# A change to a kernel

A Trainium2 kernel in raw Bass. Each change is traced through the code before it is run; then its result is given, and at the end why.

## The inputs

From the reference program:

~~~python
kernel_name = 'mk_pixart_seq_d2_seqx_r4_21d51e'
~~~

The reference program's inputs, by name, type and shape:

~~~text
x: float32 [2, 1024, 256]
cond_1024: float32 [2, 256]
ctx_1024: float32 [2, 154, 256]
mask_BxS2_ik0: int32 [2, 154]
L0_xcond_w_ada: float32 [256, 2304]
L0_xcond_b_ada: float32 [2304]
L0_xcond_w_qkv: float32 [256, 768]
L0_xcond_b_qkv: float32 [768]
L0_xcond_w_so: float32 [256, 256]
L0_xcond_b_so: float32 [256]
L0_xcond_w_q: float32 [256, 256]
L0_xcond_b_q: float32 [256]
L0_xcond_w_kv: float32 [256, 512]
L0_xcond_b_kv: float32 [512]
L0_xcond_w_co: float32 [256, 256]
L0_xcond_b_co: float32 [256]
L0_xcond_w_m1: float32 [256, 2048]
L0_xcond_b_m1: float32 [2048]
L0_xcond_w_m2: float32 [1024, 256]
L0_xcond_b_m2: float32 [256]
L1_xcond_ln1_g: float32 [256]
L1_xcond_ln1_b: float32 [256]
L1_xcond_ln3_g: float32 [256]
L1_xcond_ln3_b: float32 [256]
L1_xcond_ln2_g: float32 [256]
L1_xcond_ln2_b: float32 [256]
L1_xcond_sa_wq: float32 [256, 256]
L1_xcond_sa_bq: float32 [256]
L1_xcond_sa_wk: float32 [256, 256]
L1_xcond_sa_bk: float32 [256]
L1_xcond_sa_wv: float32 [256, 256]
L1_xcond_sa_bv: float32 [256]
L1_xcond_sa_wo: float32 [256, 256]
L1_xcond_sa_bo: float32 [256]
L1_xcond_ca_wq: float32 [256, 256]
L1_xcond_ca_bq: float32 [256]
L1_xcond_ca_wk: float32 [256, 256]
L1_xcond_ca_bk: float32 [256]
L1_xcond_ca_wv: float32 [256, 256]
L1_xcond_ca_bv: float32 [256]
L1_xcond_ca_wo: float32 [256, 256]
L1_xcond_ca_bo: float32 [256]
L1_xcond_tp_w: float32 [256, 768]
L1_xcond_tp_b: float32 [768]
L1_xcond_w1: float32 [256, 1024]
L1_xcond_b1: float32 [1024]
L1_xcond_w2: float32 [1024, 256]
L1_xcond_b2: float32 [256]
~~~

## The kernel

This version passes the check below. Parts that the changes do not touch are left out, as marked.

~~~python
from contextlib import ExitStack
import concourse.bass as bass
from concourse import mybir
F32 = mybir.dt.float32
I32 = mybir.dt.int32
ALU = mybir.AluOpType
ACT = mybir.ActivationFunctionType
AX = mybir.AxisListType
B, L, C, H, D = 2, 1024, 256, 16, 16
P = 128
TB = L // P
CK = C // P
HG, HW = 4, 32
GB = H // HG
SHIFT = 64
HID = 1024
HT = HID // P
S2 = 154
TAIL = S2 - P
TOPK = 16
SCALE = 0.25
VE = D + 1
FAR = 1e30
NPR = 8
L0, L1 = "L0_xcond_", "L1_xcond_"
COLUMNS = [(L0 + name, n) for name, n in (("b_ada", 18), ("b_q", 2), ("b_m1", 16))] + \
    [(L1 + name, n) for name, n in (("b1", 8), ("ln1_g", 2), ("ln1_b", 2), ("ln3_g", 2), ("ln3_b", 2), ("ln2_g", 2), ("ln2_b", 2))]
PADDED = ("q1", "q3", "q4", "k1", "k3", "k2", "k4")
MAX_ROW, MASK_ROW = (D, 0), (D + 1, 1)
MARKS = ("own0", "own1", "scaled0", "scaled1", "row0", "row1", "row2", "row3")
ATTENDED = (2, 3, 5, 6)
PROJECT = (1, 2, 4, 5)
ROW_TURNS = [(2, 0, 0), (2, 1, 0), (3, 0, 0), (3, 0, 1), (3, 1, 0), (3, 1, 1), (5, 0, 0), (5, 1, 0), (6, 0, 0), (6, 0, 1),
             (6, 1, 0), (6, 1, 1)]
GATE_TURNS = [(2, 0, 0), (2, 1, 0), (3, 0, 0), (3, 0, 1), (3, 1, 0), (3, 1, 1)]
OUT_TURNS = [(2, 0), (2, 1), (3, 0), (3, 1), (5, 0), (5, 1), (6, 0), (6, 1)]
STAGE_BEFORE = {(2, 0): 1, (3, 0): 2, (3, 1): 3, (5, 0): 4, (6, 0): 5, (6, 1): 6}
ATTENTION_OF = {2: 1, 3: 2, 5: 3, 6: 4}
STAGE_AFTER = {1: 2, 2: 3, 3: 5, 4: 6}
PROJECTION_OF = {1: 1, 2: 2, 3: 4, 4: 5}
ATT_OF_STAGE = {1: 1, 2: 2, 4: 3, 5: 4}
UNITS = {1: 4, 2: 2, 4: 4, 5: 2}
HAS_V = (1, 4)
S_UNITS = {1: 8, 3: 64, 4: 10}
M_UNITS = {1: 8, 3: 64, 4: 12}
PV_STEPS = {1: 2, 3: 16, 4: 2}
ROUNDS = {1: 4, 3: 32, 4: 6}
LEAD = {1: 2, 3: 4, 4: 2}
M_HEADS_4 = ((0, 2), (0, 3), (0, 0), (0, 1), (1, 2), (1, 3), (2, 2), (2, 3), (1, 0), (1, 1), (2, 0), (2, 1))
def s_tiles(a, x):
    if a != 4:
        return [2 * x, 2 * x + 1]
    return [x // 3 * 5 + i for i in ((0,), (1, 2), (3, 4))[x % 3]]
def m_head(a, i):
    return M_HEADS_4[i][1] if a == 4 else (i + 2) % 4
def attention(gi):
    return gi // 8 + 1
def batch_of(gi):
    return gi % 8 // GB
def half_heads(gi):
    return gi % GB // 2, gi % 2
RING = ("o_turn", "on_turn", "y_mm", "hat_turn", "qk", "v", "ua", "ub", "ug", "down", "ck", "cv", "ctx_turn", "mcol", "mgate", "mbv", "mtp")
def banks_of(step):
    kind = step[0]
    if kind in ("m", "m_turn", "s"):
        return (1, 2, 3, 4, 5, 6) if attention(step[1]) == 3 else (3, 4, 5, 6)
    if kind == "c_score":
        return (2, 3, 4)
    if kind == "c_turn":
        return (5,)
    if kind == "c_tail":
        return (6,)
    if kind == "o_turn":
        return (0, 1) if attention(step[1]) == 2 else (0, 1, 2)
    if kind == "down_part":
        return None if step[4] else banks_of(("y_mm",) + step[1:4])
    if kind in ("down",) or kind not in RING:
        return None
    if kind in ("ctx_turn", "ck", "cv", "mcol", "mgate", "mbv", "mtp"):
        return (0, 1, 2)
    s, b = step[1:3]
    return (0, 1) if (s, b) in ((2, 1), (3, 0), (4, 0)) else (0, 1, 2)
def attended_third(step):
    return attention(step[1]) == 3 if step[0] == "o_turn" else step[1:3] in ((3, 1), (4, 1), (5, 0))
FOLLOW_UPS = {"v": "v_copy", "ua": "ua_copy", "ub": "hid", "ug": "gelu", "on_turn": "on_copy", "y_mm": "x_sum", "hat_turn": "modulate",
           "o_turn": "o_norm", "m": "m_red", "m_turn": "m_copy", "s": "exp", "c_score": "c_exp_all", "c_turn": "c_copy", "c_tail": "c_copy",
           "cv": "cv_copy", "ctx_turn": "ctx_copy", "mcol": "mcol_add", "mgate": "mgate_add", "mbv": "mres", "mtp": "mtp_add"}
def follow_up(step):
    if step[0] == "qk":
        return ("qk_a" if step[1] == 2 or step[4] % 2 == 0 else "qk_d",) + step[1:]
    if step[0] == "ck":
        return ("ck_d" if step[1] % 2 else "ck_a", step[1])
    if step[0] == "down_part":
        return ("out_sum",) + step[1:4]
    return (FOLLOW_UPS[step[0]],) + step[1:]
class Plan:
    def __init__(self):
        self.timed, self.moved = [], []
    def at(self, time, *steps):
        self.timed.append((time, len(self.timed), steps))
    def spread(self, slots, start, end):
        for i, steps in enumerate(slots):
            self.at(start + (end - start) * i / len(slots), *steps)
    def fill(self, slots, times):
        assert len(slots) <= len(times), (len(slots), len(times))
        where = [times[i * len(times) // len(slots)] for i in range(len(slots))]
        for time, steps in zip(where, slots):
            self.at(time, *steps)
        return where
    def finish(self):
        waiting = [step for _, _, steps in sorted(self.timed, key=lambda x: x[:2]) for step in steps]
        placed, last, turn = set(), {}, {}
        self.steps, self.bank, self.before = [], {}, {}
        for step in waiting:
            if step in placed:
                continue
            banks = banks_of(step)
            if banks:
                empty = [x for x in banks if x not in last or follow_up(last[x]) in placed]
                first = banks[0] if step[0] in RING and attended_third(step) and banks[0] in empty else None
                bank = min(empty or banks, key=lambda x: turn.get(x, -1)) if first is None else first
                if not empty:
                    follow = follow_up(last[bank])
                    self.steps.append(follow)
                    placed.add(follow)
                    self.moved.append((follow, step))
                self.bank[step] = bank
                self.before[step] = last.get(bank)
                last[bank], turn[bank] = step, len(self.steps)
            self.steps.append(step)
            placed.add(step)
        assert len(self.steps) == len(waiting) == len(placed)
        self.order, self.level, counts, levels = {}, {}, {}, [0] * 8
        for step in self.steps:
            kind = "ring" if step[0] in RING else "m_ring" if step[0] in ("m", "m_turn") else "pv" if step[0] in ("pv", "c_pv") else \
                "c_turns" if step[0] in ("c_turn", "c_tail") else step[0]
            n = counts.get(kind, 0)
            counts[kind] = n + 1
            self.order[step] = n
            if step in self.bank and step[0] != "c_score":
                levels[self.bank[step]] += 1
                self.level[step] = levels[self.bank[step]]
        self.counts = counts
    def n(self, *step):
        return self.order[step]
def projection_slots(s, b, n):
    units = [("qk", s, b, n, u) for u in range(UNITS[s])]
    if s in HAS_V:
        units += [("v", s, b, n * 4 + t) for t in range(4)]
    out = [[] for _ in range(len(units) + 1)]
    for i, unit in enumerate(units):
        out[i].append(unit)
        if unit[0] == "v":
            out[i + 1].append(("v_copy",) + unit[1:])
        else:
            out[i + 1].append(("qk_a" if s == 2 or unit[4] % 2 == 0 else "qk_d",) + unit[1:])
    return out
def mlp_slots(s, b, n):
# ... lines 159 to 178 left out
    return out
def block_slots(s, b, n):
    p0, p1 = 2 * n, 2 * n + 1
    if s in ATTENDED:
        head = [[("row", s, b, p0, 0), ("row", s, b, p1, 0), ("on_turn", s, b, p0)],
                [("on_copy", s, b, p0), ("on_turn", s, b, p1)],
                [("on_copy", s, b, p1), ("y_mm", s, b, p0)],
                [("x_sum", s, b, p0), ("stats", s, b, p0), ("y_mm", s, b, p1)],
                [("x_sum", s, b, p1), ("stats", s, b, p1), ("rstd", s, b, n)]]
    else:
        head = [[("stats", s, b, p0)], [("stats", s, b, p1), ("rstd", s, b, n)]]
    head += [[("x_hat", s, b, p0), ("x_hat", s, b, p1)], [("hat_turn", s, b, n, 0), ("hat_turn", s, b, n, 1)]]
    tail = mlp_slots(s, b, n) if s in (3, 6) else projection_slots(s, b, n)
    first = [("modulate", s, b, n, k) for k in range(CK)]
    if s in (3, 6):
        first += [("row", s, b, p0, 1), ("row", s, b, p1, 1)]
    tail[0] = first + tail[0]
    return head, tail
def token_slots(s, b):
    (head0, tail0), (head1, tail1) = block_slots(s, b, 0), block_slots(s, b, 1)
    out = [[] for _ in range(len(head0) + len(tail0) + len(tail1))]
    for i, steps in enumerate(head0 + tail0):
        out[i] += steps
    for i, steps in enumerate(head1 + tail1):
        out[len(out) - len(head1) - len(tail1) + i] += steps
    return out
def gap_slots(s, b, n):
    p0, p1 = 2 * n, 2 * n + 1
    if s in ATTENDED:
        head = [[("row", s, b, p0, 0), ("row", s, b, p1, 0), ("on_turn", s, b, p0), ("on_copy", s, b, p0), ("on_turn", s, b, p1), ("on_copy", s, b, p1)],
                [("y_mm", s, b, p0), ("x_sum", s, b, p0), ("stats", s, b, p0)],
                [("y_mm", s, b, p1), ("x_sum", s, b, p1), ("stats", s, b, p1), ("rstd", s, b, n)]]
    else:
        head = [[("stats", s, b, p0), ("stats", s, b, p1), ("rstd", s, b, n)]]
    head += [[("x_hat", s, b, p0), ("x_hat", s, b, p1)],
             [x for k in range(CK) for x in (("hat_turn", s, b, n, k), ("modulate", s, b, n, k))]]
    if s == 3:
        head[-1] += [("row", s, b, p0, 1), ("row", s, b, p1, 1)]
        tail = [[("ua", s, b, n, j), ("ua_copy", s, b, n, j)] for j in range(HT)]
        tail[-1] += [("silu", s, b, n, q) for q in range(4)]
        tail += [[("ub", s, b, n, j), ("hid", s, b, n, j)] for j in range(HT)]
        for p in (p0, p1):
            tail += [[("down_part", s, b, p, 0)], [("down_part", s, b, p, 1)], [("down_part", s, b, p, 2)], [("down", s, b, p), ("out_sum", s, b, p)]]
        return head, tail
    tail = [[("qk", s, b, n, u), ("qk_a" if u % 2 == 0 else "qk_d", s, b, n, u)] for u in range(UNITS[s])]
    if s in HAS_V:
        for t in (n * 4, n * 4 + 2):
            tail.append([("v", s, b, t), ("v_copy", s, b, t), ("v", s, b, t + 1), ("v_copy", s, b, t + 1)])
    return head, tail
def joined(blocks):
    out = list(blocks[0][0])
    for i, (head, tail) in enumerate(blocks):
        tail = [list(steps) for steps in tail]
        if i + 1 < len(blocks):
            following = blocks[i + 1][0]
            at = len(tail) - len(following)
            if at < 0:
                tail += [[] for _ in range(-at)]
                at = 0
            for j, steps in enumerate(following):
                tail[at + j] += steps
        out += tail
    return out
def group_run(plan, a, start, first, then):
    rounds, lead = ROUNDS[a], LEAD[a]
    gaps = {}
    per = rounds // PV_STEPS[a]
    turn = 5 * rounds
    def time(c):
        return start + first * (min(c, turn) + lead) + then * max(c - turn, 0)
    for c in range(-lead, 9 * rounds):
        t, width = time(c), time(c + 1) - time(c)
        gs, xs = c // rounds - 1, c % rounds
        gm, xm = (c + lead) // rounds, (c + lead) % rounds
        gi_s, gi_m = (a - 1) * 8 + gs, (a - 1) * 8 + gm
        weighed = [("s", gi_s, i) for i in s_tiles(a, xs)] if gs >= 0 else []
        maxima = [("m", gi_m, i) for i in (2 * xm, 2 * xm + 1)] if gm < 8 else []
        if a != 4 and gs < 0 and c < rounds - lead:
            maxima = [("m", gi_m, i) for i in range(2 * xm, 2 * xm + 4)] if xm % 2 == 0 else []
        if a != 4 and gm > 7:
            weighed = [("s", gi_s, i) for i in range(2 * xs, 2 * xs + 4)] if xs % 2 == 0 else []
        tiles = [x for both in zip(weighed, maxima) for x in both] if len(weighed) == len(maxima) else maxima + weighed
        if tiles:
            plan.at(t, *tiles, ("scores", *tiles))
        plan.at(t + 0.3 * width, *[("m_red",) + x[1:] for x in maxima], *[("exp",) + x[1:] for x in weighed])
        if c % 2:
            gaps[c] = t + 0.6 * width
        if gm < 8 and xm == rounds - 1:
            if a == 3:
                plan.at(t + 0.5 * width, ("m_neg", gi_m))
                plan.at(time(c + 1) + 0.35 * (time(c + 2) - time(c + 1)), ("m_turn", gi_m), ("m_copy", gi_m), ("max_rows", gi_m))
            else:
                plan.at(t + 0.9 * width, ("m_turn", gi_m), ("m_copy", gi_m), ("max_rows", gi_m))
        if gs >= 0 and xs % per == per - 1:
            d = xs // per
            t1, width = time(c + 1), time(c + 2) - time(c + 1)
            plan.at(t1 + 0.4 * width, ("pv", gi_s, d))
            if (d + 1) % (PV_STEPS[a] // 2) == 0:
                half = (d + 1) // (PV_STEPS[a] // 2) - 1
                plan.at(t1 + 0.9 * width, ("o_copy", gi_s, half))
                plan.at(t1 + 1.5 * width, ("o_turn", gi_s, half))
                plan.at(t1 + 1.9 * width, ("o_norm", gi_s, half))
    return time(9 * rounds), gaps
def topk_run(plan, start, step):
    v = 0
    for b in range(B):
        for half in range(2):
            for g in range(GB):
                gi = 8 + b * GB + g
                for t in range(4 * half, 4 * half + 4):
                    plan.at(start + (v - 1.1) * step, ("c_score", gi, t, 0), ("c_score", gi, t, 1), ("c_scores", gi, t))
                    for hf in range(2):
                        t0 = start + v * step
                        plan.at(t0, ("c_top", gi, t, hf), ("c_neg", gi, t, hf))
                        plan.at(t0 + 0.5 * step, ("c_exp_all", gi, t, hf))
                        plan.at(t0 + 1.0 * step, ("c_pick", gi, t, hf))
                        v += 1
                    t1 = start + v * step
                    plan.at(t1 + 0.55 * step, ("c_tail", gi, t), ("c_turn", gi, t))
                    plan.at(t1 + 0.85 * step, ("c_copy", gi, t))
                    plan.at(t1 + 1.25 * step, ("c_pv", gi, t))
                    if t % 4 == 3:
                        plan.at(t1 + 1.6 * step, ("o_copy", gi, half))
                        plan.at(t1 + 2.0 * step, ("o_turn", gi, half))
                        plan.at(t1 + 2.4 * step, ("o_norm", gi, half))
    return start + 128 * step
def make_plan():
    plan = Plan()
    T = 0.0
    plan.at(T, ("mcol", 0), ("mcol_add", 0))
    plan.spread(token_slots(1, 0), T, T + 40)
    T = 41.0
# ... lines 311 to 316 left out
    R = 3.2
    W = ROUNDS[1] * R
# ... lines 319 to 321 left out
    end, _ = group_run(plan, 1, T, R, R)
    ctx = [[("ctx_turn", 0), ("ctx_turn", 1)], [("ctx_copy", 0), ("ctx_copy", 1)]]
    for u in range(4):
        ctx += [[("ck", u)], [("ck_d" if u % 2 else "ck_a", u)]]
    for u in range(8):
        ctx += [[("cv", u)], [("cv_copy", u)]]
    ctx.append([("stash",), ("load_w", "m1")])
    plan.spread(ctx, T + 3.3 * W, T + 5.2 * W)
    plan.spread(token_slots(2, 0), T + 6.0 * W, T + 9.4 * W)
    step = 2.6
    A2 = end + 3
    half = 32 * step
    end = topk_run(plan, A2, step)
    plan.at(A2 - 1.9, ("load_row", 1), ("load_gate", 2), ("load_out", 2), ("gate_out", 2))
    plan.spread(token_slots(2, 1), A2 + 5, A2 + 37 * step)
    plan.at(A2 + 4, ("load_gate", 3), ("load_w", "m2a"), ("gate_m2", 0))
    plan.at(A2 + half, ("load_row", 2), ("load_gate", 4), ("load_out", 3), ("gate_out", 3), ("load_gate", 5), ("load_row", 3))
    plan.at(A2 + 50 * step, ("load_w", "wb1"))
    three = [block_slots(3, 0, n) for n in range(2)]
    plan.spread(three[0][0] + three[0][1], A2 + half + 6 * step, A2 + 2 * half + 6 * step)
    plan.spread(three[1][0] + three[1][1], A2 + 2 * half + 6.1 * step, A2 + 3.5 * half)
    plan.at(A2 + 3.5 * half, ("load_row", 4), ("load_w", "m2b"), ("gate_m2", 1))
    plan.spread(token_slots(4, 0), A2 + 3.5 * half + 0.1, A2 + 4 * half - 2 * step)
    T = end + 3.5 * step
    plan.at(T, ("reload",), ("load_row", 5), ("load_out", 4))
    plan.at(T + 20, ("tails_set",))
    R0, R1 = 2.6, 1.75
    W0, W1 = ROUNDS[3] * R0, ROUNDS[3] * R1
    A3 = T + 0.1
    end, gaps = group_run(plan, 3, A3, R0, R1)
    early = [gaps[c] + 0.1 * x for c in range(-3, 28, 2) for x in range(2)] + [gaps[c] for c in range(29, 121, 2)]
    three, four = [gap_slots(3, 1, n) for n in range(2)], [gap_slots(4, 1, n) for n in range(2)]
    first, second = ([(head, tail[0:4:2]) for head, tail in four], [tail[1:4:2] + tail[4:] for _, tail in four])
    where = plan.fill(joined(three + first), early)
    plan.at(where[len(three[0][0]) + len(three[0][1]) + len(three[1][1]) - 8] + 0.1, ("load_w", "w1"), ("load_row", 6), ("load_row", 7), ("load_out", 5))
    plan.fill(second[0] + second[1], [gaps[c] for c in range(123, 158, 2)])
    where = plan.fill(joined([gap_slots(5, 0, n) for n in range(2)]), [gaps[c] for c in range(163, 256, 2)])
    plan.at(where[-1] + 0.1, ("load_row", 8), ("load_out", 6))
    R = 2.6
    W = ROUNDS[4] * R
    A4 = end + 2 - W
    end, _ = group_run(plan, 4, A4, R, R)
# ... lines 364 to 380 left out
def memory(nc, ctx):
    m = Memory()
    at = 16512
    place = {}
    def sb(name, shape, dt=F32, offset=None):
        nonlocal at
        size = 4
        for n in shape[1:]:
            size *= n
        size = (size + 31) // 32 * 32
        where = at if offset is None else offset
        if offset is None:
            at += size
        place[name] = where
        return nc.alloc_sbuf_tensor_at(name, shape, dt, offset=where)
# ... lines 396 to 408 left out
    m.stats = sb("stats", [P, 2, 6])
    m.mean_var = sb("mean_var", [P, B * TB, 2])
    m.var_eps = sb("var_eps", [P, B * TB])
    m.rstd = sb("rstd", [P, B * TB])
# ... lines 413 to 417 left out
    m.top = sb("top", [P, 2, 2, TOPK])
    m.neg2 = sb("neg2", [P, 4, 2])
# ... lines 420 to 442 left out
    m.x_hat = sb("x_hat", [P, 4, C])
# ... lines 444 to 453 left out
    slots = [sb(f"slot{i}", [P, 2, L]) for i in range(6)]
# ... lines 455 to 465 left out
    def scratch(name, shape):
        nonlocal at2
        size = 4
        for n in shape[1:]:
            size *= n
        at2 += (size + 31) // 32 * 32
        return nc.alloc_sbuf_tensor_at(name, shape, F32, offset=at2 - (size + 31) // 32 * 32)
# ... lines 473 to 479 left out
    m.bank = [ctx.enter_context(nc.psum_tensor(f"bank{i}", [P, 512], F32)) for i in range(8)]
    m.kc_dram = nc.dram_tensor("kc_dram", (P, CK * 2 * B * S2), F32).ap()
    m.vc_dram = nc.dram_tensor("vc_dram", (P, B * H * VE), F32).ap()
    m.vt_dram = nc.dram_tensor("vt_dram", (TAIL, B * H * VE), F32).ap()
    m.mask_dram = nc.dram_tensor("mask_dram", (1, B * S2), F32).ap()
    m.rows_dram = nc.dram_tensor("rows_dram", (B, 9, C), F32).ap()
    sem = lambda name: ctx.enter_context(nc.semaphore(name))
# ... lines 487 to 493 left out
    m.max_in, m.vt_in, m.kc_in, m.vc_in = [sem(f"max_in{i}") for i in range(2)], sem("vt_in"), sem("kc_in"), sem("vc_in")
    m.rows_stored, m.mask_stored, m.stashed, m.out_stored = sem("rows_stored"), sem("mask_stored"), sem("stashed"), sem("out_stored")
    m.bias_done, m.mod_done, m.rows_done, m.mask_done, m.zeroed = (sem(n) for n in ("bias_done", "mod_done", "rows_done", "mask_done", "zeroed"))
    m.recip_done, m.stats_done, m.aggr_done, m.hat_done, m.max_all, m.tails_done = (
        sem(n) for n in ("recip_done", "stats_done", "aggr_done", "hat_done", "max_all", "tails_done"))
    m.picked, m.left1_done, m.left2_done = sem("picked"), sem("left1_done"), sem("left2_done")
    m.silu_c_done, m.silu_done, m.o_copied, m.all_done = (
        sem(n) for n in ("silu_c_done", "silu_done", "o_copied", "all_done"))
    m.ident_done, m.consts, m.var_done, m.rstd_done, m.row_added, m.out_gated, m.m2_gated, m.neg_done, m.pick_done, m.mask_set, m.marked = (
        sem(n) for n in ("ident_done", "consts", "var_done", "rstd_done", "row_added", "out_gated", "m2_gated", "neg_done", "pick_done", "mask_set", "marked"))
    return m
def column_map(m):
    col, i = {}, 0
    for name, n in COLUMNS:
        col[name] = m.columns[:, i:i + n]
        i += n
    return col
class Signals:
    def __init__(self, m, plan):
        self.m, self.plan = m, plan
        self.h_order = [step[1:4] for step in plan.steps if step[0] == "hat_turn" and step[4] == 0]
        self.pair_order = [step[1:4] for step in plan.steps if step[0] == "on_turn"]
        self.h_index = {key: i for i, key in enumerate(self.h_order)}
        self.pair_index = {key: i for i, key in enumerate(self.pair_order)}
        self.s_of = [step[1:] for step in plan.steps if step[0] == "s"]
        self.o_order = [step[1:] for step in plan.steps if step[0] == "o_copy"]
    def bank(self, *step):
        return self.m.bank[self.plan.bank[step]]
    def free(self, *step):
        return self.m.free[self.plan.bank[step]]
    def freed(self, *step):
        return self.m.free[self.plan.bank[step]], self.plan.level[step]
    def emptied(self, *step):
        before = self.plan.before[step]
        if before is None:
            return []
        if before[0] == "c_score":
            v = self.plan.order[before]
            return [(self.m.left1_done, 2 * v + 2), (self.m.all_done, v + 1)]
        return [self.freed(*before)]
    def ran(self, *step):
        return self.m.p_mm, self.plan.order[step] + 1
    def pv(self, *step):
        kind = "c_pv" if attention(step[0]) == 2 else "pv"
        return self.m.pv_done, self.plan.order[(kind,) + step] + 1
    def group_end(self, gi):
        a = attention(gi)
        return self.pv(gi, TB - 1 if a == 2 else PV_STEPS[a] - 1)
    def weighed(self, gi, i):
        return self.pv(gi, i // (S_UNITS[attention(gi)] // PV_STEPS[attention(gi)]))
    def last_reader(self, key):
        s, b, n = key
        if s in HAS_V:
            return ("v", s, b, n * 4 + 3)
        if s in PROJECT:
            return ("qk", s, b, n, UNITS[s] - 1)
        return ("ub" if s == 3 else "ug", s, b, n, HT - 1)
    def normed(self, s, b, half):
        return self.freed("o_turn", (ATTENTION_OF[s] - 1) * 8 + b * GB + GB - 1, half)
    def projected(self, gi, n, units):
        s, b = PROJECTION_OF[attention(gi)], batch_of(gi)
        u = half_heads(gi)[0]
        return [self.freed("qk", s, b, n, u + 2 * x) for x in units]
    def slot_left(self, s, b, u, odd):
        g = 2 * (u % 2) + odd
        groups = {(1, 0): [], (1, 1): [], (2, 0): [0], (2, 1): [4], (4, 0): [g] + ([11] if g == 0 else []),
                  (4, 1): [[15], [15], [16], [17]][g], (5, 0): [18 + g // 2], (5, 1): [20 + g // 2]}[(s, b)]
        return [self.group_end(gi) for gi in groups]
def since(eng, signal):
    sem, value = signal
    if value > 0:
        eng.wait_ge(sem, value)
K_UNITS = [(x, mt) for x in range(2) for mt in range(CK)]
V_UNITS = [(x, b, tail) for x in range(2) for b in range(B) for tail in range(2)]
def hidden_free(g, key):
    s, b, n = key
    if n == 1:
        return [g.ran("down", s, b, 1)]
    return [{(3, 0): g.group_end(7), (3, 1): g.ran("down", 3, 0, 3), (6, 0): g.ran("down", 3, 1, 3), (6, 1): g.ran("down", 6, 0, 3)}[(s, b)]]
def padded_names(s, u):
    name = {1: ("q1", "k1"), 4: ("q3", "k3"), 5: ("q4",)}[s][u // 2]
    return PADDED.index(name), "scaled" if u < 2 else "own"
def place_of(m, s, b, n, u, odd):
    tiles = m.q_of if u < 2 else m.k_of
    return tiles[ATT_OF_STAGE[s], b, 2 * (u % 2) + odd][:, n * 512:(n + 1) * 512]
def parts_of(tile):
    kind, gi, i = tile
    at = attention(gi)
    if at == 1:
        return 4
    return min(3, TB - M_HEADS_4[i][0] * 3) if at == 4 and kind == "m" else 1
def operands(m, tile, j):
    kind, gi, i = tile
    at, b = attention(gi), batch_of(gi)
# ... lines 588 to 614 left out
    for step in plan.steps:
        kind = step[0]
        if step in plan.bank and kind not in ("m", "s", "c_score"):
# ... lines 618 to 738 left out
        elif kind in ("ua", "ub", "ug"):
# ... lines 740 to 752 left out
        elif kind in ("down_part", "down"):
# ... lines 754 to 855 left out
                    last = nc.tensor.matmul(g.bank("c_score", gi, t, hf)[:, hh * C:hh * C + S2], m.q2[b][rows, u, t * P:(t + 1) * P],
                                            m.kc[rows, u, hh, b, :], start=True, stop=True)
# ... lines 858 to 888 left out
def scalar_program(nc, act, m, plan, g, a):
# ... lines 890 to 901 left out
    def scale_shift(s, b, k):
        if s <= 3:
            return m.mod[:, (s - 1) * 4 + 2 + k, b:b + 1], m.mod[:, (s - 1) * 4 + k, b:b + 1]
        name = {4: "ln1", 5: "ln3", 6: "ln2"}[s]
        return col[L1 + name + "_g"][:, k:k + 1], col[L1 + name + "_b"][:, k:k + 1]
    for step in plan.steps:
        kind = step[0]
# ... lines 909 to 957 left out
        elif kind == "qk_a":
# ... lines 959 to 966 left out
            if s == 2:
                nc.scalar.activation(m.q2[b][:, u, n * 512:(n + 1) * 512], g.bank("qk", s, b, n, u)[:, :], ACT.Identity,
                                     bias=col[L0 + "b_q"][:, u:u + 1], scale=SCALE).then_inc(g.free("qk", s, b, n, u), 1)
            else:
                name, factor = padded_names(s, u)
                c = MARKS.index(factor + "0")
                for odd in range(2):
                    last = nc.scalar.activation(place_of(m, s, b, n, u, odd), g.bank("qk", s, b, n, u)[:, :], ACT.Identity,
                                                bias=m.padded[:, name, odd, u % 2:u % 2 + 1], scale=m.marks[:, c + odd:c + odd + 1])
                last.then_inc(g.free("qk", s, b, n, u), 1)
        elif kind == "v_copy":
            _, s, b, t = step
# ... lines 979 to 981 left out
            nc.scalar.activation(m.v[b][:, t, :, 0:D], g.bank("v", s, b, t)[:, 0:C].rearrange("p (h d) -> p h d", d=D),
                                 ACT.Copy).then_inc(g.free("v", s, b, t), 1)
        elif kind == "ua_copy":
            _, s, b, n, j = step
# ... lines 986 to 991 left out
        elif kind == "silu":
# ... lines 993 to 995 left out
            both = m.hidden[:, 2 * q:2 * q + 2, :].rearrange("p j t -> p (j t)")
            nc.scalar.activation(both, both, ACT.Silu).then_inc(m.silu_done, 1)
        elif kind == "gelu":
            _, s, b, n, j = step
# ... lines 1000 to 1014 left out
        elif kind == "o_copy":
            _, gi, half = step
            i = plan.order[step]
            act.wait_ge(*g.pv(gi, 4 * half + 3 if attention(gi) == 2 else (half + 1) * PV_STEPS[attention(gi)] // 2 - 1))
            if i >= 2:
                act.wait_ge(*g.ran("o_turn", *g.o_order[i - 2]))
            nc.scalar.activation(m.o_st[:, i % 2, :], m.bank[7][:, :], ACT.Copy).then_inc(m.o_copied, 1)
        elif kind == "c_exp_all":
            v = plan.order[step]
            act.wait_ge(m.neg_done, v + 1)
            act.wait_ge(m.left1_done, 2 * v + 2)
            if v == 0:
                act.wait_ge(*g.group_end(7))
            since(act, (m.pick_done, v - 3))
            bank = g.bank("c_score", *step[1:])
            for hh in range(2):
                last = nc.scalar.activation(m.exp_all[:, v % 4, hh, :], bank[:, hh * C:hh * C + S2], ACT.Exp, bias=m.neg2[:, v % 4, hh:hh + 1])
            last.then_inc(m.all_done, 1)
        elif kind == "c_copy":
            _, gi, t = step
            u = plan.order[step]
            act.wait_ge(m.turned, 2 * u + 2)
            if u:
                act.wait_ge(m.pv_done, plan.n("c_pv", gi, t))
            nc.scalar.activation(m.probs_t[:, HG * P:], g.bank("c_tail", gi, t)[:, 0:P], ACT.Copy).then_inc(g.free("c_tail", gi, t), 1)
            nc.scalar.activation(m.probs_t[:, 0:HG * P], g.bank("c_turn", gi, t)[:, :], ACT.Copy).then_inc(g.free("c_turn", gi, t), 1)
def vector_program(nc, dve, m, plan, g, a):
    col = column_map(m)
    ada_col = col[L0 + "b_ada"]
    nc.vector.memset(m.bank[7][:, :], 0.0).then_inc(m.zeroed, 1)
    dve.wait_ge(m.cols_in, 80)
    nc.vector.tensor_scalar(col[L0 + "b_q"], col[L0 + "b_q"], SCALE, None, ALU.mult).then_inc(m.bias_done, 1)
    queries = m.padded[:, 0:3, :, :]
    nc.vector.tensor_scalar(queries, queries, SCALE, None, ALU.mult).then_inc(m.zeroed, 1)
    dve.wait_ge(m.zeroed, 2)
    nc.vector.tensor_tensor(m.padded[:, :, :, :], m.padded[:, :, :, :], m.pad_ones[:, :, :, :], ALU.add).then_inc(m.bias_done, 1)
    def x_ready(s, b, p):
        if s == 1:
            return (m.x_in[b][p], 48 if p == 3 else 16)
        return g.freed("down_part", 3, b, p, 0) if s == 4 else g.freed("y_mm", s, b, p)
    for step in plan.steps:
        kind = step[0]
# ... lines 1057 to 1073 left out
        elif kind == "mask":
            dve.wait_ge(m.mask_in, 48)
            nc.vector.tensor_scalar(m.mask_c[:, 0, :], m.mask_i[:, 0, :], 0, None, ALU.not_equal).then_inc(m.mask_done, 1)
            nc.vector.tensor_scalar(m.mask_c[0:TAIL, 1, :], m.mask_i[0:TAIL, 1, :], 0, None, ALU.not_equal).then_inc(m.mask_done, 1)
            nc.vector.tensor_scalar(m.mrow[:, :, :], m.mrow_i[:, :, :], 0, -FAR, ALU.is_equal, ALU.mult).then_inc(m.mask_done, 1)
        elif kind == "mgate_add":
            i = step[1]
# ... lines 1081 to 1128 left out
                last = nc.vector.tensor_scalar(place_of(m, s, b, n, u, odd), g.bank("qk", s, b, n, u)[:, :], m.marks[:, c + odd:c + odd + 1],
                                               m.padded[:, name, odd, u % 2:u % 2 + 1], ALU.mult, ALU.add)
# ... lines 1131 to 1169 left out
            nc.vector.tensor_tensor(both, both, g.bank("y_mm", s, b, p)[:, :], ALU.add).then_inc(g.free("y_mm", s, b, p), 1)
# ... lines 1171 to 1204 left out
            nc.vector.tensor_tensor(both, both, g.bank("down_part", s, b, p, 0)[:, :], ALU.add).then_inc(g.free("down_part", s, b, p, 0), 1)
# ... lines 1206 to 1233 left out
        elif kind == "c_top":
# ... lines 1235 to 1245 left out
            for hh in range(2):
                dve.wait_ge(m.left1_done, 2 * v + hh + 1)
                nc.vector.max(m.top[:, v % 2, hh, 8:16], m.left1[:, v % 2, hh, :]).then_inc(m.picked, 1)
            since(dve, (m.pick_done, v - 3))
            for hh in range(2):
                dve.wait_ge(m.picked, 4 * v + hh + 3)
                nc.vector.match_replace(m.left2[:, v % 4, hh, :], m.top[:, v % 2, hh, 8:16], m.left1[:, v % 2, hh, :], -FAR).then_inc(m.left2_done, 1)
def gpsimd_program(nc, pool, m, plan, g, a):
    nc.gpsimd.memset(m.ident[:, :], 0.0).then_inc(m.ident_done, 1)
    pool.wait_ge(m.ident_done, 1)
    nc.gpsimd.affine_select(out=m.ident[:, :], in_=m.ident[:, :], compare_op=ALU.not_equal, fill=1.0, base=0, pattern=[[-1, P]],
                            channel_multiplier=1).then_inc(m.ident_done, 1)
    nc.gpsimd.memset(m.power[:, :], -0.5)
    for step in plan.steps:
        kind = step[0]
        if kind == "rstd":
            _, s, b, n = step
            t, i = b * TB + 4 * n, plan.order[step]
            pool.wait_ge(m.aggr_done, plan.n("stats", s, b, 2 * n + 1) + 1)
            nc.gpsimd.tensor_scalar(m.var_eps[:, t:t + 4], m.mean_var[:, t:t + 4, 1], 1e-6 if s <= 3 else 1e-5, None, ALU.add).then_inc(m.var_done, 1)
            pool.wait_ge(m.var_done, i + 1)
            nc.gpsimd.tensor_tensor(m.rstd[:, t:t + 4], m.var_eps[:, t:t + 4], m.power[:, :], ALU.pow).then_inc(m.rstd_done, 1)
        elif kind == "mask":
            for b in range(B):
                nc.gpsimd.memset(m.v[b][:, :, :, D:VE], 1.0).then_inc(m.consts, 1)
        elif kind == "ctx_copy" and step[1] == 0:
            pool.wait_ge(m.rows_stored, 16)
            pool.wait_ge(m.mask_stored, 16)
            nc.gpsimd.memset(m.vt[:, :, :, :], 0.0).then_inc(m.consts, 1)
            nc.gpsimd.memset(m.kt[:, :, :, :, :], 0.0).then_inc(m.consts, 1)
            nc.gpsimd.memset(m.vc[:, :, :, D:VE], 1.0).then_inc(m.mask_set, 1)
            pool.wait_ge(*g.ran("ctx_turn", CK - 1))
            nc.gpsimd.memset(m.v_tail[:, 0, :, :, D:VE], 1.0).then_inc(m.mask_set, 1)
            pool.wait_ge(m.mask_done, 2)
            for b in range(B):
                nc.gpsimd.tensor_copy(m.vc_late[:, b, :, D:VE], m.mask_c[:, 0, b:b + 1].unsqueeze(2).to_broadcast([P, H, 1])).then_inc(m.mask_set, 1)
                nc.gpsimd.tensor_copy(m.v_tail[:, 1, b, :, D:VE],
                                      m.mask_c[0:TAIL, 1, b:b + 1].unsqueeze(2).to_broadcast([TAIL, H, 1])).then_inc(m.mask_set, 1)
        elif kind == "row":
            _, s, b, p, second = step
            t, j = b * TB + 2 * p, ROW_TURNS.index((s, b, second))
            pool.wait_ge(m.row_in[j % 2], 16 * (j // 2 + 1))
            pool.wait_ge(m.hat_done, plan.n("x_hat", STAGE_BEFORE[(s, second)], b, p) + 1)
            both = m.x[:, t:t + 2, :]
            nc.gpsimd.tensor_tensor(both, both, m.res_row[:, j % 2, :].unsqueeze(1).to_broadcast([P, 2, C]), ALU.add).then_inc(m.row_added, 1)
        elif kind == "gate_out":
            j = step[1]
            s, b = OUT_TURNS[j]
            q = GATE_TURNS.index((s, b, 0))
            pool.wait_ge(m.gate_in[q % 2], 16 * (q // 2 + 1))
            pool.wait_ge(m.out_in[j % 2], 16 * (j // 2 + 1))
            w = m.w_out[:, j % 2, :, :]
            nc.gpsimd.tensor_tensor(w, w, m.gate_row[:, q % 2, :].unsqueeze(1).to_broadcast([P, CK, C]), ALU.mult).then_inc(m.out_gated, 1)
        elif kind == "gate_m2":
            b = step[1]
            q = GATE_TURNS.index((3, b, 1))
            pool.wait_ge(m.gate_in[q % 2], 16 * (q // 2 + 1))
            pool.wait_ge(m.m2_in, 16 * (b + 1))
            w = m.m2[:, :, :]
            nc.gpsimd.tensor_tensor(w, w, m.gate_row[:, q % 2, :].unsqueeze(1).to_broadcast([P, HT, C]), ALU.mult).then_inc(m.m2_gated, 1)
        elif kind == "c_neg":
            v = plan.order[step]
            pool.wait_ge(m.picked, 4 * v + 2)
            since(pool, (m.all_done, v - 3))
            nc.gpsimd.tensor_scalar(m.neg2[:, v % 4, :], m.top[:, v % 2, :, 0], -1.0, None, ALU.mult).then_inc(m.neg_done, 1)
        elif kind == "c_pick":
            _, gi, t, hf = step
            v = plan.order[step]
            u = v // 2
            pool.wait_ge(m.left2_done, 2 * v + 2)
            pool.wait_ge(m.all_done, v + 1)
            since(pool, (m.turned, 2 * (u - 1)))
            hh = slice(2 * hf, 2 * hf + 2)
            if v == 0:
                pool.wait_ge(*g.group_end(7))
                nc.gpsimd.memset(m.tails[:, :, :, :], 0.0).then_inc(m.consts, 1)
                pool.wait_ge(m.consts, 5)
            left, weights = m.left2[:, v % 4, :, :], m.exp_all[:, v % 4, :, :]
            nc.gpsimd.tensor_scalar(left, left, -FAR, None, ALU.is_equal).then_inc(m.marked, 1)
            pool.wait_ge(m.marked, v + 1)
            nc.gpsimd.tensor_tensor(m.tails[:, u % 2, hh, 0:TAIL], left[:, :, P:S2], weights[:, :, P:S2], ALU.mult)
            nc.gpsimd.tensor_tensor(m.probs[:, u % 2, hh, :], left[:, :, 0:P], weights[:, :, 0:P], ALU.mult).then_inc(m.pick_done, 1)
def sync_program(nc, sp, m, plan, g, a, out):
    kp = lambda name: a[name].rearrange("(k p) n -> p k n", p=P)
    def load_x(b, pairs):
        for p in pairs:
            t = b * TB + 2 * p
            if p < 3:
                sp.dma_start(m.x[:, t:t + 2, :], a["x"][b, SHIFT + 2 * p * P:SHIFT + (2 * p + 2) * P, :].rearrange("(t p) c -> p t c", p=P)
                             ).then_inc(m.x_in[b][p], 16)
            else:
                sp.dma_start(m.x[:, t, :], a["x"][b, SHIFT + 6 * P:SHIFT + 7 * P, :]).then_inc(m.x_in[b][p], 16)
                sp.dma_start(m.x[0:P - SHIFT, t + 1, :], a["x"][b, L - SHIFT:L, :]).then_inc(m.x_in[b][p], 16)
                sp.dma_start(m.x[P - SHIFT:P, t + 1, :], a["x"][b, 0:SHIFT, :]).then_inc(m.x_in[b][p], 16)
# ... lines 1340 to 1351 left out
    for step in plan.steps:
        kind = step[0]
# ... lines 1354 to 1467 left out
    plan = make_plan()
# ... lines 1469 to 1473 left out
            def _(sp):
                sync_program(nc, sp, m, plan, g, a, out)
            @block.gpsimd
            def _(pool):
                gpsimd_program(nc, pool, m, plan, g, a)
            @block.tensor
            def _(pe):
                pe.wait_ge(m.ident_done, 2)
                tensor_program(nc, pe, m, plan, g, a)
            @block.scalar
            def _(act):
                scalar_program(nc, act, m, plan, g, a)
            @block.vector
            def _(dve):
                vector_program(nc, dve, m, plan, g, a)
def kernel(**inputs):
# ... lines 1490 to 1514 left out
    for name, value in inputs.items():
        value = _np.ascontiguousarray(value)
        arrays["in_" + name] = value
        aps[name] = nc.dram_tensor("in_" + name, value.shape, _mybir.dt.from_np(value.dtype), kind="ExternalInput").ap()
    out = nc.dram_tensor("out_x", (B, L, C), F32, kind="ExternalOutput").ap()
# ... lines 1520 to 1523 left out
~~~

## The check

Each version is built for the chip and then run in the instruction-level simulator with its race detector on. The run must end, and the outputs must be finite and agree with the reference within bounds. A version can fail by a data race, a semaphore race, a deadlock, NaN or inf, wrong values, a read of memory that it has not written, or a refusal by the build. The simulator fills memory that was never written with NaN and refuses most reads of bytes that still belong to an earlier tile. The race detector takes semaphore waits and drains, with what follows from them, as order. Queue order serves between TensorE's matmuls and transposes, except in the row-tile case below; on another engine it does not order a compute instruction's write after an earlier compute instruction's read, whatever the distance. It also counts as data races, when nothing orders them, two engines on one PSUM bank and 32-partition quadrant, reads included; two matmuls from different row tiles of one tiling mode into one bank and quadrant; and two Pool instructions in which different Q7 cores both read or both write the same 16 partitions, the cores being counted from each operand's start partition. A wait on an engine's compute instruction covers its earlier compute instructions. Most reads of SBUF or PSUM bytes last written under another tensor's name are refused, padding included.

## Change 1, to the kernel above

~~~diff
--- before.py
+++ after.py
@@ -65,13 +65,13 @@
     if kind in ("m", "m_turn", "s"):
         return (1, 2, 3, 4, 5, 6) if attention(step[1]) == 3 else (3, 4, 5, 6)
     if kind == "c_score":
-        return (2, 3, 4)
+        return (1, 2, 3, 4)
     if kind == "c_turn":
         return (5,)
     if kind == "c_tail":
         return (6,)
     if kind == "o_turn":
-        return (0, 1) if attention(step[1]) == 2 else (0, 1, 2)
+        return (0, 6) if attention(step[1]) == 2 else (0, 1, 2)
     if kind == "down_part":
         return None if step[4] else banks_of(("y_mm",) + step[1:4])
     if kind in ("down",) or kind not in RING:
@@ -79,9 +79,10 @@
     if kind in ("ctx_turn", "ck", "cv", "mcol", "mgate", "mbv", "mtp"):
         return (0, 1, 2)
     s, b = step[1:3]
-    return (0, 1) if (s, b) in ((2, 1), (3, 0), (4, 0)) else (0, 1, 2)
-def attended_third(step):
-    return attention(step[1]) == 3 if step[0] == "o_turn" else step[1:3] in ((3, 1), (4, 1), (5, 0))
+    return (0, 6) if (s, b) in ((2, 1), (3, 0), (4, 0)) else (0, 1, 2)
+def own_bank(step):
+    return attention(step[1]) in (2, 3) if step[0] == "o_turn" else step[1:3] in ((2, 1), (3, 0), (4, 0), (3, 1), (4, 1), (5, 0))
+ON_VECTOR = ("x_sum", "stats", "rstd", "x_hat", "hid", "qk_d", "out_sum")
 FOLLOW_UPS = {"v": "v_copy", "ua": "ua_copy", "ub": "hid", "ug": "gelu", "on_turn": "on_copy", "y_mm": "x_sum", "hat_turn": "modulate",
            "o_turn": "o_norm", "m": "m_red", "m_turn": "m_copy", "s": "exp", "c_score": "c_exp_all", "c_turn": "c_copy", "c_tail": "c_copy",
            "cv": "cv_copy", "ctx_turn": "ctx_copy", "mcol": "mcol_add", "mgate": "mgate_add", "mbv": "mres", "mtp": "mtp_add"}
@@ -101,11 +102,12 @@
     def spread(self, slots, start, end):
         for i, steps in enumerate(slots):
             self.at(start + (end - start) * i / len(slots), *steps)
-    def fill(self, slots, times):
+    def fill(self, slots, times, late=0.0):
         assert len(slots) <= len(times), (len(slots), len(times))
         where = [times[i * len(times) // len(slots)] for i in range(len(slots))]
         for time, steps in zip(where, slots):
-            self.at(time, *steps)
+            for step in steps:
+                self.at(time + late if step[0] in ON_VECTOR else time, step)
         return where
     def finish(self):
         waiting = [step for _, _, steps in sorted(self.timed, key=lambda x: x[:2]) for step in steps]
@@ -117,7 +119,7 @@
             banks = banks_of(step)
             if banks:
                 empty = [x for x in banks if x not in last or follow_up(last[x]) in placed]
-                first = banks[0] if step[0] in RING and attended_third(step) and banks[0] in empty else None
+                first = banks[0] if step[0] in RING and own_bank(step) and banks[0] in empty else None
                 bank = min(empty or banks, key=lambda x: turn.get(x, -1)) if first is None else first
                 if not empty:
                     follow = follow_up(last[bank])
@@ -215,12 +217,13 @@
     if s == 3:
         head[-1] += [("row", s, b, p0, 1), ("row", s, b, p1, 1)]
         tail = [[("ua", s, b, n, j), ("ua_copy", s, b, n, j)] for j in range(HT)]
-        tail[-1] += [("silu", s, b, n, q) for q in range(4)]
+        for j in ((HT - 1,) if b else (3, HT - 1)):
+            tail[j] += [("silu", s, b, n, q) for q in range(j // 4 * 2 * (1 - b), (j + 1) // 2)]
         tail += [[("ub", s, b, n, j), ("hid", s, b, n, j)] for j in range(HT)]
         for p in (p0, p1):
             tail += [[("down_part", s, b, p, 0)], [("down_part", s, b, p, 1)], [("down_part", s, b, p, 2)], [("down", s, b, p), ("out_sum", s, b, p)]]
         return head, tail
-    tail = [[("qk", s, b, n, u), ("qk_a" if u % 2 == 0 else "qk_d", s, b, n, u)] for u in range(UNITS[s])]
+    tail = [[("qk", s, b, n, u), ("qk_a" if s == 2 or u % 2 == 0 else "qk_d", s, b, n, u)] for u in range(UNITS[s])]
     if s in HAS_V:
         for t in (n * 4, n * 4 + 2):
             tail.append([("v", s, b, t), ("v_copy", s, b, t), ("v", s, b, t + 1), ("v_copy", s, b, t + 1)])
@@ -280,28 +283,29 @@
                 plan.at(t1 + 1.9 * width, ("o_norm", gi_s, half))
     return time(9 * rounds), gaps
 def topk_run(plan, start, step):
-    v = 0
+    u = 0
     for b in range(B):
         for half in range(2):
             for g in range(GB):
                 gi = 8 + b * GB + g
                 for t in range(4 * half, 4 * half + 4):
-                    plan.at(start + (v - 1.1) * step, ("c_score", gi, t, 0), ("c_score", gi, t, 1), ("c_scores", gi, t))
+                    t0 = start + u * step
+                    plan.at(t0 - 0.75 * step, ("c_score", gi, t, 0), ("c_score", gi, t, 1), ("c_scores", gi, t))
                     for hf in range(2):
-                        t0 = start + v * step
-                        plan.at(t0, ("c_top", gi, t, hf), ("c_neg", gi, t, hf))
-                        plan.at(t0 + 0.5 * step, ("c_exp_all", gi, t, hf))
-                        plan.at(t0 + 1.0 * step, ("c_pick", gi, t, hf))
-                        v += 1
-                    t1 = start + v * step
-                    plan.at(t1 + 0.55 * step, ("c_tail", gi, t), ("c_turn", gi, t))
-                    plan.at(t1 + 0.85 * step, ("c_copy", gi, t))
-                    plan.at(t1 + 1.25 * step, ("c_pv", gi, t))
+                        t1 = t0 + 0.5 * hf * step
+                        plan.at(t1, ("c_top", gi, t, hf))
+                        plan.at(t1 + 0.1 * step, ("c_neg", gi, t, hf))
+                        plan.at(t1 + 0.25 * step, ("c_exp_all", gi, t, hf))
+                        plan.at(t1 + 0.5 * step, ("c_pick", gi, t, hf))
+                    plan.at(t0 + 1.5 * step, ("c_tail", gi, t), ("c_turn", gi, t))
+                    plan.at(t0 + 1.6 * step, ("c_copy", gi, t))
+                    plan.at(t0 + 2.0 * step, ("c_pv", gi, t))
                     if t % 4 == 3:
-                        plan.at(t1 + 1.6 * step, ("o_copy", gi, half))
-                        plan.at(t1 + 2.0 * step, ("o_turn", gi, half))
-                        plan.at(t1 + 2.4 * step, ("o_norm", gi, half))
-    return start + 128 * step
+                        plan.at(t0 + 2.2 * step, ("o_copy", gi, half))
+                        plan.at(t0 + 2.6 * step, ("o_turn", gi, half))
+                        plan.at(t0 + 3.1 * step, ("o_norm", gi, half))
+                    u += 1
+    return start + u * step
 def make_plan():
     plan = Plan()
     T = 0.0
@@ -328,28 +332,27 @@
     ctx.append([("stash",), ("load_w", "m1")])
     plan.spread(ctx, T + 3.3 * W, T + 5.2 * W)
     plan.spread(token_slots(2, 0), T + 6.0 * W, T + 9.4 * W)
-    step = 2.6
+    step = 5.2
     A2 = end + 3
-    half = 32 * step
+    half = 16 * step
     end = topk_run(plan, A2, step)
     plan.at(A2 - 1.9, ("load_row", 1), ("load_gate", 2), ("load_out", 2), ("gate_out", 2))
-    plan.spread(token_slots(2, 1), A2 + 5, A2 + 37 * step)
     plan.at(A2 + 4, ("load_gate", 3), ("load_w", "m2a"), ("gate_m2", 0))
-    plan.at(A2 + half, ("load_row", 2), ("load_gate", 4), ("load_out", 3), ("gate_out", 3), ("load_gate", 5), ("load_row", 3))
-    plan.at(A2 + 50 * step, ("load_w", "wb1"))
-    three = [block_slots(3, 0, n) for n in range(2)]
-    plan.spread(three[0][0] + three[0][1], A2 + half + 6 * step, A2 + 2 * half + 6 * step)
-    plan.spread(three[1][0] + three[1][1], A2 + 2 * half + 6.1 * step, A2 + 3.5 * half)
-    plan.at(A2 + 3.5 * half, ("load_row", 4), ("load_w", "m2b"), ("gate_m2", 1))
-    plan.spread(token_slots(4, 0), A2 + 3.5 * half + 0.1, A2 + 4 * half - 2 * step)
-    T = end + 3.5 * step
+    def under(first, last, slots, per=1):
+        return plan.fill(slots, [A2 + (first + (i + 0.5) / per - 0.15) * step for i in range(int((last - first) * per))], 0.4 * step)
+    under(1, 17, joined([gap_slots(2, 1, n) for n in range(2)]))
+    plan.at(A2 + 17.5 * step, ("load_row", 2), ("load_gate", 4), ("load_out", 3), ("gate_out", 3), ("load_gate", 5), ("load_row", 3))
+    plan.at(A2 + 18 * step, ("load_w", "wb1"))
+    under(18.5, 64, joined([gap_slots(3, 0, 0), gap_slots(3, 0, 1), gap_slots(4, 0, 0), gap_slots(4, 0, 1)]), 2)
+    plan.at(A2 + 57 * step, ("load_row", 4), ("load_w", "m2b"), ("gate_m2", 1))
+    T = end + 0.3 * step
     plan.at(T, ("reload",), ("load_row", 5), ("load_out", 4))
     plan.at(T + 20, ("tails_set",))
     R0, R1 = 2.6, 1.75
     W0, W1 = ROUNDS[3] * R0, ROUNDS[3] * R1
     A3 = T + 0.1
     end, gaps = group_run(plan, 3, A3, R0, R1)
-    early = [gaps[c] + 0.1 * x for c in range(-3, 28, 2) for x in range(2)] + [gaps[c] for c in range(29, 121, 2)]
+    early = [gaps[c] + 0.1 * x for c in range(1, 28, 2) for x in range(2)] + [gaps[c] for c in range(29, 121, 2)]
     three, four = [gap_slots(3, 1, n) for n in range(2)], [gap_slots(4, 1, n) for n in range(2)]
     first, second = ([(head, tail[0:4:2]) for head, tail in four], [tail[1:4:2] + tail[4:] for _, tail in four])
     where = plan.fill(joined(three + first), early)
@@ -497,10 +500,10 @@
     m.recip_done, m.stats_done, m.aggr_done, m.hat_done, m.max_all, m.tails_done = (
         sem(n) for n in ("recip_done", "stats_done", "aggr_done", "hat_done", "max_all", "tails_done"))
     m.picked, m.left1_done, m.left2_done = sem("picked"), sem("left1_done"), sem("left2_done")
-    m.silu_c_done, m.silu_done, m.o_copied, m.all_done = (
-        sem(n) for n in ("silu_c_done", "silu_done", "o_copied", "all_done"))
-    m.ident_done, m.consts, m.var_done, m.rstd_done, m.row_added, m.out_gated, m.m2_gated, m.neg_done, m.pick_done, m.mask_set, m.marked = (
-        sem(n) for n in ("ident_done", "consts", "var_done", "rstd_done", "row_added", "out_gated", "m2_gated", "neg_done", "pick_done", "mask_set", "marked"))
+    m.silu_c_done, m.silu_done, m.o_copied, m.neg_done, m.all_done = (
+        sem(n) for n in ("silu_c_done", "silu_done", "o_copied", "neg_done", "all_done"))
+    m.ident_done, m.consts, m.var_done, m.rstd_done, m.row_added, m.out_gated, m.m2_gated, m.pick_done, m.mask_set, m.marked = (
+        sem(n) for n in ("ident_done", "consts", "var_done", "rstd_done", "row_added", "out_gated", "m2_gated", "pick_done", "mask_set", "marked"))
     return m
 def column_map(m):
     col, i = {}, 0
@@ -1019,6 +1022,11 @@
             if i >= 2:
                 act.wait_ge(*g.ran("o_turn", *g.o_order[i - 2]))
             nc.scalar.activation(m.o_st[:, i % 2, :], m.bank[7][:, :], ACT.Copy).then_inc(m.o_copied, 1)
+        elif kind == "c_neg":
+            v = plan.order[step]
+            act.wait_ge(m.picked, 4 * v + 2)
+            since(act, (m.all_done, v - 3))
+            nc.scalar.activation(m.neg2[:, v % 4, :], m.top[:, v % 2, :, 0], ACT.Copy, scale=-1.0).then_inc(m.neg_done, 1)
         elif kind == "c_exp_all":
             v = plan.order[step]
             act.wait_ge(m.neg_done, v + 1)
@@ -1303,11 +1311,6 @@
             pool.wait_ge(m.m2_in, 16 * (b + 1))
             w = m.m2[:, :, :]
             nc.gpsimd.tensor_tensor(w, w, m.gate_row[:, q % 2, :].unsqueeze(1).to_broadcast([P, HT, C]), ALU.mult).then_inc(m.m2_gated, 1)
-        elif kind == "c_neg":
-            v = plan.order[step]
-            pool.wait_ge(m.picked, 4 * v + 2)
-            since(pool, (m.all_done, v - 3))
-            nc.gpsimd.tensor_scalar(m.neg2[:, v % 4, :], m.top[:, v % 2, :, 0], -1.0, None, ALU.mult).then_inc(m.neg_done, 1)
         elif kind == "c_pick":
             _, gi, t, hf = step
             v = plan.order[step]
~~~

### Trace

1. The diff in order.
   - `banks_of`: `c_score` gains bank 1. Attention-2 `o_turn`, and ring steps of stages (2,1), (3,0), (4,0), go from (0, 1) to (0, 6). `c_tail` stays on (6,).
   - `attended_third` becomes `own_bank`, with more stages. `ON_VECTOR` is new.
   - `fill` gains `late`. `finish` calls `own_bank`.
   - `gap_slots`: silu is split for b=0, and s=2 uses `qk_a`.
   - `topk_run`: new times, one unit per tile u.
   - `make_plan`: step is 5.2, `under(...)` replaces `spread`, and `early` starts at c=1.
   - `memory`: `neg_done` is created in another tuple.
   - `c_neg` moves from Pool to ScalarE (`neg2`, `top`, `picked`, `all_done`, `neg_done`).

2. `c_neg` on ScalarE. It waits `picked >= 4v+2` and `all_done >= v-3`, then writes `neg2[:, v % 4, :]`. For v=0 the waits are picked 2 and none. For v=4 they are picked 18 and all_done 1, so the exp of v=0 has finished reading slot 0. For v=127 they are picked 510 and all_done 124. The exp then waits `neg_done, v + 1`, incremented by the same queue earlier, since `c_neg` is placed at +0.1 and `c_exp_all` at +0.25. The operands are SBUF fp32 with an immediate scale, which ScalarE accepts.
   The Pool block removed carried the waits `picked` and `all_done`. Does `c_pick` lose anything? It has its own `left2_done 2v+2` and `all_done v+1`, so the reads of `left2` and `exp_all` stay ordered. The reuse of `top[:, v % 2]` by VectorE hangs on left-out lines of `c_top`.

3. Silu split. For b=0, j=3 gives `range(0, 2)`, and j=7 gives `range(2, 4)`. For b=1, j=7 gives `range(0, 4)`. Every q in 0..3 occurs once, each after ua 2q+1, so coverage is complete. `qk_a` for s=2 agrees with `follow_up`, which returns `qk_a` when step[1] is 2.

4. Do the slot counts fit the `assert` in `fill`?
   - Stage 2: each head has 5 slots and each tail 2. Joined: 5 + 5 + 2 = 12, against int(16) = 16 times.
   - Stages 3 and 4 with b=0: the stage 3 head has 3+1+1 = 5 slots, its tail 8+8+8 = 24. The stage 4 head has 3, its tail 4+2 = 6. Joined: 5+24+24+6+6 = 65, against int(45.5*2) = 91.
   - `early`: 28 + 46 = 74 times, against 5+24+24+3+2 = 58 slots.
   All three fit.

5. Score banks. `c_score` on bank 1 uses `emptied`, which returns `left1_done 2v+2` and `all_done v+1` for a step after a score. `c_exp_all` waits `left1_done 2v+2` before it reads the bank, so VectorE and ScalarE do not meet there. The PE wait of `c_score` is in a left-out line.

6. Bank 6 is now shared by the ring and by `c_tail`, which has no other bank. In `finish`, a step whose banks are all occupied places the holder's follow-up first: `follow = follow_up(last[bank])`. That is sound only if everything the follow-up needs is already placed. For `down_part` the follow-up is `("out_sum",) + step[1:4]`, but the group ends with `("down", s, b, p)`, three slots after part 0. Can `down_part` sit in bank 6 when a `c_tail` comes?
   Preference for bank 0 requires `step[0] in RING`. RING holds "down" but not "down_part". So `first` is None for `down_part`, and the bank is `min(empty, key=turn)`, the least recently used of (0, 6).

7. Times of the first group, in units of step from A2. `under(18.5, 64, ..., 2)` gives time i = 18.5 + (i+0.5)/2 - 0.15 = 18.6 + i/2. Slot k takes index floor(91k/65) = floor(1.4k). The vector follow-ups come 0.4 later.
   - Block (3,0,0): head slots 0-4, ua 5-12, ub 13-20, downs 21-28.
   - Slot 19 (ub j=6): index 26, time 31.6, with `hid` at 32.0.
   - Slot 20 (ub j=7): index 28, time 32.6, with `hid` at 33.0.
   - Slot 21 (`down_part` p=0, part 0): index 29, time 33.1.
   - Slot 22 (part 1): index 30, time 33.6. Slot 23 (part 2): index 32, time 34.6.
   - Slot 24 (`down`): index 33, time 35.1, with `out_sum` at 35.5.
   Tile u has `c_tail` at u+1.5 and `c_copy` at u+1.6: u=31 at 32.5 and 32.6, u=32 at 33.5 and 33.6.

8. Bank choice by hand.
   - At 32.5, `c_tail` of u=31 takes bank 6 and `turn[6]` is set.
   - At 32.6, ub j=7 is in RING and `own_bank` is true for (3,0). Bank 0 is empty because the `hid` of j=6 was placed at 32.0. It takes bank 0, and `turn[0]` is set later than `turn[6]`.
   - At 33.0, `hid` j=7 is placed, so bank 0 is empty. `c_copy` of u=31 was placed about 32.6, so bank 6 is empty.
   - At 33.1, `down_part` part 0 finds both empty, and `turn[6] < turn[0]`, so it takes bank 6.
   Could an `o_turn` alter that? These come at u+2.6 for u%4 == 3: 29.6 (u=27), then 33.6 (u=31). Neither lies between 32.5 and 33.1.

9. At 33.5 the `c_tail` of u=32 arrives with banks (6,). `last[6]` is the `down_part` and its `out_sum` is not placed, so `empty` is []. The plan emits `out_sum (3,0,0)`, then `c_tail`. `down_part` parts 1 and 2 and `down` (35.1) follow later. The later `out_sum` entry is skipped by `if step in placed: continue`, and the final length assertion compares against `waiting`, in which every step occurs once, so it holds.

10. What the engines do with that order. Part 0 has started the bank on PE. PE then reaches `c_tail`, a generic banked step (`kind not in ("m", "s", "c_score")`), whose `emptied` is `freed(down_part)`: bank 6's free count raised by `out_sum`, `.then_inc(g.free("down_part", s, b, p, 0), 1)`. The wait of `out_sum` on VectorE is in a left-out line. Its only sensible signal is `g.ran("down", s, b, p)`: `down_part` is not in RING and has no count in that series, while `hidden_free` uses `ran("down", ...)`. `down` stands behind the blocked `c_tail` on PE. PE waits for VectorE and VectorE waits for PE. Without that wait nothing would order the sum after PE's matmuls into the bank, a data race instead.

11. Before this change, stage (3,0) used (0, 1) and `c_tail` had bank 6 alone, so no single-bank step could force an early `out_sum`. Lines 364 to 380 of `make_plan` and parts of `build` are left out; a check there on `moved` cannot be told.

12. Ranking. The cycle at tile u=32 of the top-k run follows from plan arithmetic alone and is met on every schedule. The alternatives are a data race if `out_sum` has no wait for `down`, or a refusal by an unseen check. The `c_neg` move and the silu split show no fault. The forecast is a deadlock between the PE queue at `c_tail` and the VectorE queue at `out_sum`.

Verdict before the run: it deadlocks (chance of passing: 5 in 100).

### Result

The version deadlocked.

~~~text
DeadlockException: Deadlock detected!
simulate(): machine quiescent with 5 timeline(s) still parked — deadlock:
  Core 0: PE waits for ACT, ACT waits for PE.
  Core 0: PE is stuck at I-3979 (EventSemaphore, just before kernel.py:867): free6 (Sem107) is 69 and must be >= 70. ACT I-10737 (Activation, kernel.py:1047) would add 1, but comes 1 instruction after I-10736, where ACT is stuck; 259 more instructions would add to it.
  Core 0: ACT is stuck at I-10736 (EventSemaphore, just before kernel.py:1047): turned (Sem111) is 64 and must be >= 66. PE I-3980 (Matmult, kernel.py:867) would add 1, but comes 1 instruction after I-3979, where PE is stuck; 63 more instructions would add to it.
  Core 0: DVE is stuck at I-15383 (EventSemaphore, just before kernel.py:1213): p_mm (Sem100) is 142 and must be >= 144. PE I-3992 (Matmult, kernel.py:691) would add 1, but comes 11 instructions after I-3979, where PE is stuck; 250 more instructions would add to it.
  Core 0: SP is stuck at I-232 (DMACopy, kernel.py:1404): row_added (Sem174) is 12 and must be >= 14. PL I-926 (TensorTensor, kernel.py:1298) would add 1, but comes 13 instructions after I-905, where PL is stuck; 35 more instructions would add to it.
  Core 0: PL is stuck at I-905 (EventSemaphore, just before kernel.py:1327): left2_done (Sem164) is 134 and must be >= 136. DVE I-15399 (MatchReplace, kernel.py:1260) would add 1, but comes 10 instructions after I-15383, where DVE is stuck; 121 more instructions would add to it.
~~~

## Trying a fix

Steps 8 to 10 found it: PE at `c_tail` of tile 32 (`turned` 66) needs `free6` 70 from `out_sum`; DVE needs `p_mm` 144 from the later `down`. This repair is to keep `down_part` off bank 6 and never force an unfinished sum, also when ring steps choose.

~~~diff
--- before.py
+++ after.py
@@ -74,5 +74,5 @@
         return (0, 6) if attention(step[1]) == 2 else (0, 1, 2)
     if kind == "down_part":
-        return None if step[4] else banks_of(("y_mm",) + step[1:4])
+        return None if step[4] else tuple(x for x in banks_of(("y_mm",) + step[1:4]) if x != 6)
     if kind in ("down",) or kind not in RING:
         return None
@@ -121,5 +121,6 @@
                 empty = [x for x in banks if x not in last or follow_up(last[x]) in placed]
                 first = banks[0] if step[0] in RING and own_bank(step) and banks[0] in empty else None
-                bank = min(empty or banks, key=lambda x: turn.get(x, -1)) if first is None else first
+                ready = empty or [x for x in banks if last[x][0] != "down_part" or ("down",) + last[x][1:4] in placed]
+                bank = min(ready, key=lambda x: turn.get(x, -1)) if first is None else first
                 if not empty:
                     follow = follow_up(last[bank])
~~~

Stage (3,0) sums now stay in bank 0, so `c_tail` can only force follow-ups whose producers are already placed. A ring step that finds both banks busy, such as `y_mm` near a `c_copy`, takes bank 6 instead of forcing an open sum. The ready list keeps bank 6 and cannot be empty there. The risk left is a second fault hidden later, for instance where `reload` now precedes the last `c_pv`, or in left-out lines. Chance of passing: 75 in 100.

The patched version passed the check.

The pass confirms that the planner's order was the fault. Nothing was run on a chip, and no run tested either hunk alone. The patch cures the cycle: `out_sum` can no longer be forced before `down`. It gives up bank 6 for the sums of stage (3, 0), while other ring steps of that stage keep it. The risk that the try names in `reload` did not show.

## Why change 1 failed

A forced follow-up must not precede the matmul that closes its accumulation group. In the failing version `finish` does not enforce this: `follow = follow_up(last[bank])` is placed whether or not `down` has been. Before the change `down_part` of stage (3, 0) had banks (0, 1) and `c_tail` had bank 6, so the two could not meet.

A chip would hang too: the semaphore waits are unsatisfiable, which the Trainium skill's page on debugging hangs names as a cause.

The trace in hindsight. The forecast was right. Steps 6 to 10 decided it and hold.

Step 10 guessed the wait of `out_sum`, whose line is left out; the message's stuck DVE wait, just before line 1213 with the add of `out_sum`, settles it, and with it the data-race alternative. The message pairs PE with ACT because, of the instructions that would add to `free6`, it names the `c_copy` of tile 32; that copy follows the blocked `c_tail`, so the increment that PE needs is the one of `out_sum`. Step 12 overstates when it derives the cycle from plan arithmetic alone: the arithmetic gives the order, and the cycle also needs the wait that step 10 guessed. Step 11 left a possible check on `moved` open; the failing program was built and simulated, so none refused it. Step 5 rested on the left-out PE wait of `c_score`, and step 2 on the left-out start of `c_top`; the patched version keeps both and passed.

To carry over. When a planner's bank pool is changed so that a multi-step accumulation shares a bank with steps that may find none of their banks empty, place them by time and check that a forced follow-up cannot land before the group's last matmul.
